# A change to a kernel

A Trainium2 kernel in raw Bass. Each change is traced through the code before it is run; then its result is given, and at the end why.

## The inputs

From the reference program:

~~~python
kernel_name = 'mk_xattn_ffn_d4_seqx_r4_2afb4a'
~~~

The reference program's inputs, by name, type and shape:

~~~text
x: float32 [16, 112, 256]
ctx_1024: float32 [16, 375, 256]
mask_1x1xSxS2_ik0: int32 [1, 1, 112, 375]
mask_SxS2_bk0: bool [112, 375]
L0_xattn_W_q: float32 [256, 256]
L0_xattn_b_q: float32 [256]
L0_xattn_W_k: float32 [256, 256]
L0_xattn_b_k: float32 [256]
L0_xattn_W_v: float32 [256, 256]
L0_xattn_b_v: float32 [256]
L0_xattn_W_o: float32 [256, 256]
L0_xattn_b_o: float32 [256]
L0_ffn_router_DE: float32 [256, 8]
L0_ffn_w1_eDF: float32 [8, 256, 704]
L0_ffn_w3_eDF: float32 [8, 256, 704]
L0_ffn_w2_eFD: float32 [8, 704, 256]
L0_ffn_ws1_DF: float32 [256, 704]
L0_ffn_ws3_DF: float32 [256, 704]
L0_ffn_ws2_FD: float32 [704, 256]
L1_xattn_Wq: float32 [256, 256]
L1_xattn_bq: float32 [256]
L1_xattn_Wk: float32 [256, 256]
L1_xattn_bk: float32 [256]
L1_xattn_Wv: float32 [256, 256]
L1_xattn_bv: float32 [256]
L1_ffn_gate_w: float32 [8, 256]
L1_ffn_W1: float32 [8, 384, 256]
L1_ffn_W2: float32 [8, 256, 192]
L1_ffn_Ws1: float32 [768, 256]
L1_ffn_Ws2: float32 [256, 384]
L2_xattn_Wq: float32 [1024, 256]
L2_xattn_Wk: float32 [1024, 256]
L2_xattn_Wv: float32 [1024, 256]
L2_xattn_Wo: float32 [256, 1024]
L2_xattn_bo: float32 [256]
L2_ffn_Wr: float32 [256, 8]
L2_ffn_br: float32 [8]
L2_ffn_W1: float32 [8, 256, 512]
L2_ffn_b1: float32 [8, 512]
L2_ffn_W2: float32 [8, 512, 256]
L2_ffn_b2: float32 [8, 256]
L3_xattn_Wq: float32 [256, 256]
L3_xattn_Wk: float32 [256, 256]
L3_xattn_Wv: float32 [256, 256]
L3_xattn_Wo: float32 [256, 256]
L3_ffn_router_w: float32 [8, 256]
L3_ffn_router_b: float32 [8]
L3_ffn_w1: float32 [8, 256, 1024]
L3_ffn_b1: float32 [8, 1024]
L3_ffn_w2: float32 [8, 1024, 256]
L3_ffn_b2: float32 [8, 256]
L3_ffn_gamma: float32 [256]
L3_ffn_beta: float32 [256]
~~~

## The kernel

This version passes the check below. Parts that the changes do not touch are left out, as marked.

~~~python
from contextlib import ExitStack
import concourse.bass as bass
import numpy as np
from concourse import mybir
F32 = mybir.dt.float32
F32R = mybir.dt.float32r
I32 = mybir.dt.int32
U8 = mybir.dt.uint8
U32 = mybir.dt.uint32
ALU = mybir.AluOpType
ACT = mybir.ActivationFunctionType
AX_X = mybir.AxisListType.X
P = 128
B = 16
S = 112
SK = 375
KT = 125
NKT = SK // KT
SKE = SK + SK % 2
D = 256
ND = D // P
E = 8
CHUNK = 4
NCH = B // CHUNK
TOK = CHUNK * S
EPS = 1e-5
BIG = 1e30
ATT = {
# ... lines 29 to 49 left out
PT_AT = after(PR_AT, 3 * SK)
QM_AT = after(PT_AT, 2 * NKT * S)
# ... lines 52 to 71 left out
class Att:
    def __init__(self, L, sems, before):
        a = ATT[L]
        self.L, self.H, self.dh = L, a["H"], a["dh"]
        self.a = a
        self.W = self.H * self.dh
        self.NO = self.W // P
# ... lines 79 to 82 left out
        self.masked = a["fill"] is not None
        self.stack = self.dh == 16
        self.halves = self.W == 1024
        self.lag, self.NR, self.NP = (3, 3, 8) if self.stack else (2, 3, 2) if self.halves else (2, 2, 2)
        self.together = 4 if self.stack else 2 if self.halves else 1
        self.banks = [5, 6, 7] if self.stack else [6, 7]
        self.GB = len(self.banks)
        self.QG = min(4, self.NO)
# ... lines 91 to 98 left out
        self.index = {s[1:5]: s[5] for s in self.gens}
        (self.gen_ready, self.scores, self.maxed, self.probs, self.pt_psum, self.pv, self.norm, self.chain, self.pt_sbuf,
         self.ctx_landed, self.gen_free) = (sems[k] for k in ATT_SEMS)
# ... lines 102 to 109 stand in the diff
        self.turns = []
        turned = [0, 0]
        for g in range(self.G):
# ... lines 113 to 116 left out
        self.b0 = [p.b0[k] + (len(range(k, p.NG, p.GB)) if k < p.GB else 0) for k in range(3)] if p else [0, 0, 0]
# ... lines 118 to 123 left out
    def on_vector(self, g):
        if self.H == 1:
            return 0
        return int(not self.stack or g % 8 in (1, 4, 7))
    def head(self, g):
        i = g % self.H
# ... lines 130 to 142 stand in the diff
        out = []
        if self.a["wo"]:
            out += [(gen("o"), self.NO * 0.43, norm + 2)]
# ... lines 146 to 163 left out
        H, G, lag = self.H, self.G, self.lag
# ... lines 165 to 249 left out
    def gen_index(self, kind, b, o=0, h=0):
        return self.index[(kind, b, o, h)]
ATT_SEMS = dict(
# ... lines 253 to 259 left out
    chain="attention_chain",
    pt_sbuf="probsT_in_sbuf",
    ctx_landed="ctx_landed",
    gen_free="product_evacuated",
# ... lines 264 to 267 left out
        self.L, self.F = L, f["F"]
# ... lines 269 to 287 left out
class Moe:
    def __init__(self, L, sem, sems, before):
        f = FFN[L]
        self.L, self.F, self.gated, self.K, self.NS = L, f["F"], f["gated"], f["K"], f["shared"]
# ... lines 292 to 300 left out
        self.padded = self.F % P != 0
        self.streamed = L == 0
        self.NX = NSLOT if self.streamed else 2 * NSLOT
        self.at = PLACE[L]
# ... lines 305 to 327 left out
        (self.x_stored, self.xT_ps, self.xT_sb, self.bhid, self.bact, self.bmid, self.mT_ps, self.mT_sb, self.bout,
         self.yb, self.gathered, self.shid, self.sact, self.smid, self.sout, self.sadded) = (sems[k] for k in MOE_SEMS)
        self.bx, self.ys, self.back = sems["bx"], sems["ys"], sems["back"]
# ... lines 331 to 352 left out
        self.fill = [range(lead + m * inner // self.M, lead + (m + 1) * inner // self.M) for m in range(self.M)]
# ... lines 354 to 364 left out
def build(nc, A):
    ctx = ExitStack()
    with ctx:
        sb = lambda name, shape, dt=F32: ctx.enter_context(nc.sbuf_tensor(name, shape, dt))
        sem = lambda name: ctx.enter_context(nc.semaphore(name))
        bank = [ctx.enter_context(nc.psum_tensor(f"bank{k}", [P, 512], F32)) for k in range(8)]
# ... lines 371 to 377 stand in the diff
        rstd = sb("rstd", [S, B])
        nmr = sb("nmr", [S, B])
        xn = sb("xn", [S, 2, 2, D])
        def within(at, name, shape, dt=F32):
            with nc.sbuf_tensor(f"below_{name}", [P, at], F32), nc.sbuf_tensor(name, shape, dt) as t:
                return t
        kS = within(KT_AT, "kS", [P, 2, 8 * SKE])
        qS = within(QM_AT, "qS", [P, 2, 16 * S])
        wH = within(WF_AT, "weight_halves", [P, 2, 2, ND * 1024], F32R)
        with nc.sbuf_tensor("ctx_halves", [P, 2, ND, SKE], F32R) as ctxH:
# ... lines 388 to 391 left out
        def part(at, n, rows=P):
            return arena[0:rows, at:at + n]
        ctxT = part(CTX_AT, 2 * ND * SKE).rearrange("p (b k t) -> p b k t", b=2, k=ND)
        kT = part(KT_AT, 2 * 8 * SKE).rearrange("p (b n) -> p b n", b=2)
        qm = part(QM_AT, 2 * 16 * S).rearrange("p (b n) -> p b n", b=2)
        V = part(V_AT, 2 * NKT * 1024, KT).rearrange("p (b n) -> p b n", b=2)
        sm = part(SM_AT, 2 * SK, S).rearrange("p (b t) -> p b t", b=2)
        pr = part(PR_AT, 3 * SK, S).rearrange("p (b t) -> p b t", b=3)
# ... lines 400 to 403 left out
        mx = sb("mx", [S, 3])
        sums = sb("sums", [S, 2, 16])
        rinv = sb("rinv", [S, 2, 16])
        maskf = sb("maskf", [S, SK])
        maskb = sb("maskb", [S, SK], U8)
        flag = sb("flag", [S, 2])
# ... lines 410 to 422 stand in the diff
        wF = part(WF_AT, 2 * SLOT1).rearrange("p (s n) -> p s n", s=2)
        hg = oT[:, 0:2 * 512].rearrange("p (b n) -> p b n", b=2)
# ... lines 425 to 451 left out
        maski = mid[0:S, 1, 0:SK].bitcast(I32)
# ... lines 453 to 459 left out
        consts = sem("constants_ready")
# ... lines 461 to 464 left out
        att_sems = {k: sem(v) for k, v in ATT_SEMS.items() if k not in ("pt_sbuf", "ctx_landed", "gen_free")}
        att_sems["pt_sbuf"] = [sem("probsT_by_scalar"), sem("probsT_by_vector")]
# ... lines 467 to 477 stand in the diff
        lowered = sem("l1a_lowest_ready")
        both_landed = [sem(f"l1a_ctx_landed{k}") for k in range(8)]
        att = []
        for L in range(4):
            att.append(Att(L, att_sems, att[-1] if att else None))
# ... lines 483 to 488 left out
        for L in range(3):
# ... lines 490 to 499 left out
        padded = sem("values_padded")
# ... lines 501 to 503 left out
        kTv = lambda t, b: kflat[:, b % t.NV * (2 * 8 * SKE // t.NV):][:, 0:t.NO * SK].rearrange("p (o t) -> p o t", t=SK)
# ... lines 505 to 507 left out
        ctxK = lambda b: part(KT_AT + b % 8 * ND * SKE, ND * SKE).rearrange("p (k t) -> p k t", k=ND)
# ... lines 509 to 512 left out
        pTb = lambda t, g: (pT8 if t.stack else pT)[:, g % t.NP, :]
# ... lines 514 to 524 left out
        def w_shared(f, q=0):
            at = f.at["shared"] + q * f.size
            n = ND * f.F
# ... lines 528 to 534 stand in the diff
        def finish(eng, n):
            eng.drain().then_inc(stage_done, 1)
            eng.wait_ge(stage_done, 3 * (n + 1))
        def ln_stats(dve, k, of):
# ... lines 539 to 547 left out
            dve.scalar_tensor_tensor(out=nmr[:, :], in0=mv[:, :, 0], scalar=-1.0, in1=rstd[:, :],
                                     op0=ALU.mult, op1=ALU.mult).then_inc(ln.dve, 1)
            dve.wait_ge(ln.dve, at + 2 * B + 2)
        def ln_std(act, k):
            act.wait_ge(ln.dve, ln.at(k) + 2 * B)
            act.activation(std[:, :], mv[:, :, 1], ACT.Sqrt, bias=epsc[0:S, :]).then_inc(ln.act, 1)
        def ln_vector(dve, k):
            ln_stats(dve, k, xb)
            for pair in range(B // 2):
                if pair >= 2 and k != 2:
                    dve.wait_ge(ln.ps, k // 2 * (B // 2) + pair - 1)
                for bb in range(2):
                    b = 2 * pair + bb
                    ins = dve.tensor_scalar(xnl(k, b), xb(b), rstd[:, b:b + 1], nmr[:, b:b + 1],
                                            ALU.mult, ALU.add)
                ins.then_inc(ln.xn, 1)
        def ln_scalar(act, k):
            ln_std(act, k)
            for pair in range(B // 2):
                act.wait_ge(ln.ps, k // 2 * (B // 2) + pair + 1)
                act.activation(xnT[:, :, pair * 2 * S:(pair + 1) * 2 * S],
                               bank[pair % 2][:, 0:ND * 2 * S].rearrange("p (k t) -> p k t", k=ND),
                               ACT.Copy).then_inc(ln.xT, 1)
        def fold_tensor(pe):
            wqT, wkT = w_att(1, 0), w_att(1, 1)
            bq, bk = (lambda e: biasA[:, 0, e:e + 1]), (lambda e: biasA[:, 1, e:e + 1])
# ... lines 574 to 579 left out
            for e in range(ND):
                pe.matmul(bank[3][0:S, 0:D], bk(e).broadcast_to([P, S]), wqT[:, e, :],
# ... lines 582 to 597 left out
        def shift_rows(pool):
            pool.wait_ge(folded_sb, 1)
            done = 0
            for c in range(NCH):
# ... lines 602 to 605 left out
                pool.tensor_tensor(products, rows1[:, four, :], key_shift.unsqueeze(1).broadcast_to([S, CHUNK, D]),
                                   ALU.mult).then_inc(shifted, 1)
# ... lines 608 to 660 left out
        def freed(eng, t, n):
            eng.wait_ge(t.gen_free[n % t.GB], t.b0[n % t.GB] + n // t.GB + 1)
        def freed_all(eng, t, kind, b):
            for k in range(t.GB):
                former = [s[5] for s in t.gens if s[1] == kind and s[2] == b and s[5] % t.GB == k]
# ... lines 666 to 670 left out
        def att_tensor(pe, t):
# ... lines 672 to 674 left out
            def gen(kind, b, o, h, n):
# ... lines 676 to 714 left out
                elif kind == "i" and t.stack:
                    pe.wait_ge(t.chain, t.ch0 + t.prep + (b + 1) * t.NC)
                    for j in range(t.NO):
                        m = pe.transpose(dst[:, j * S:(j + 1) * S], heads16[:, j * P:(j + 1) * P], ident[0:S, 0:S])
                elif kind == "i":
                    if o == 0:
                        pe.wait_ge(t.chain, t.ch0 + t.prep + (b + 1) * t.NC)
# ... lines 722 to 744 left out
            for s in t.plan:
                if s[0] == "gen":
                    gen(*s[1:])
                elif s[0] == "scores":
                    g = s[1]
                    b, h = g // H, t.head(g)
                    if h == 8 and t.stack:
                        pe.wait_ge(t.stacked8[b % 2], STACK_DMAS[1] * (b // 2 + 1))
                    if h == 0 and t.stack:
                        pe.wait_ge(t.stacked[b % 2], STACK_DMAS[0] * (b // 2 + 1))
# ... lines 755 to 774 left out
                elif s[0] == "turn":
# ... lines 776 to 779 left out
                    for k in range(NKT):
                        m = pe.transpose(bank[2 + g % 2][0:KT, k * S:(k + 1) * S],
                                         pr[:, g % t.NR, k * KT:(k + 1) * KT], ident[0:S, 0:S])
                    m.then_inc(t.pt_psum, 1)
                elif s[0] == "pv":
# ... lines 785 to 794 left out
                    for k in range(NKT):
                        for j in range(t.together):
                            flags = dict(start=(k == 0), stop=(k == NKT - 1), skip_group_check=True)
                            if t.stack:
# ... lines 799 to 818 left out
        def att_vector(dve, t):
            L, H, dh, per = t.L, t.H, t.dh, t.per
            n_chain = t.ch0
# ... lines 822 to 828 stand in the diff
                dve.tensor_reduce(flag[:, 0:1], sm[:, 0, :], AX_X, ALU.max).then_inc(t.chain, 1)
                dve.wait_ge(t.chain, n_chain + 3)
                if L == 0:
                    dve.reciprocal(flag[:, 1:2], flag[:, 0:1]).then_inc(t.chain, 1)
                else:
                    dve.tensor_scalar(flag[:, 1:2], flag[:, 0:1], 1e-9, None, ALU.max).then_inc(t.chain, 1)
                    dve.wait_ge(t.chain, n_chain + 4)
                    dve.reciprocal(flag[:, 1:2], flag[:, 1:2]).then_inc(t.chain, 1)
                n_chain += 4 if L == 0 else 5
                dve.wait_ge(t.chain, n_chain)
                dve.tensor_tensor(fac[:, :], flag[:, 0:1], flag[:, 1:2], ALU.mult).then_inc(t.chain, 1)
                n_chain += 1
                dve.wait_ge(t.chain, n_chain)
            if t.a["bo"]:
                dve.wait_ge(loaded["bias0"] if L == 0 else loaded["bo2"], 16 * (4 if L == 0 else 1))
                dve.tensor_tensor(x[:, :].rearrange("p (b d) -> p b d", d=D),
                                  x[:, :].rearrange("p (b d) -> p b d", d=D),
                                  boB[0:S, :].unsqueeze(1).broadcast_to([S, B, D]), ALU.add)\
                    .then_inc(t.chain, 1)
# ... lines 848 to 854 stand in the diff
            qscale = -t.a["scale"]
            def halve(upper, lower, of, n):
                dve.tensor_copy(upper, of).then_inc(t.halved, 1)
                dve.wait_ge(t.halved, n + 1)
                dve.tensor_tensor(lower, of, upper.bitcast(F32), ALU.subtract).then_inc(t.halved, 1)
# ... lines 860 to 862 left out
                    dve.wait_ge(t.gen_ready, values_done(t, b - 1))
                halve(ctxH[:, 0], ctxH[:, 1], ctxT[:, b % 2, :, :], 4 + 2 * b)
            if t.halves:
# ... lines 866 to 884 stand in the diff
                    freed(dve, t, n)
                    m = min(4, t.NO)
                    both = oT[:, o * S:(o + m) * S]
                    sums_of = bank[4][:, b % 2 * 2 * S:(b % 2 + 1) * 2 * S] if t.stack else bank[4 + o // 4][:, 0:4 * S]
                    ins = dve.tensor_tensor(both, sums_of, both, ALU.mult)
# ... lines 890 to 910 stand in the diff
                                            qscale, None, ALU.mult)
                elif kind == "v" and t.stack:
                    if b == 0 and o == 0:
                        dve.wait_ge(padded, 1)
                    ins = dve.tensor_tensor(pad_of(b, o), src[0:KT, 0:D].rearrange("p (j e d) -> p j e d", e=2, d=16),
                                            bvB[0:KT, :].rearrange("p (j e d) -> p j e d", e=2, d=16), ALU.add)
                elif kind == "o" and H == 1:
                    dve.wait_ge(bv_added, b // 2 + 1)
                    dve.wait_ge(t.chain, t.ch0 + b + 1)
                    ins = dve.scalar_tensor_tensor(out=xb(b), in0=src[0:S, 0:D], scalar=rinv[:, 0, b % 16:b % 16 + 1],
                                                   in1=xb(b), op0=ALU.mult, op1=ALU.add)
                elif kind == "o":
                    ins = dve.tensor_tensor(xb(b), src[0:S, 0:D], xb(b), ALU.add)
                else:
                    logits = src[0:S, 0:2 * E].rearrange("p (b e) -> p b e", e=E)
                    out = lgt[:, (b - 1) * E:(b + 1) * E].rearrange("p (b e) -> p b e", e=E)
                    if L == 2:
                        if b == 1:
                            dve.wait_ge(loaded["r2"], 32)
                        ins = dve.tensor_tensor(out, logits, brB[:, :].unsqueeze(1).broadcast_to([S, 2, E]), ALU.add)
                    else:
                        ins = dve.tensor_copy(out, logits)
                ins.then_inc(t.gen_free[n % t.GB], 1)
            def row_stats(b):
                freed(dve, t, t.gen_index("o", b))
                dve.bn_stats(stats[:, b, :], xb(b)).then_inc(ln.dve, 1)
            def row_norm(pair, i):
# ... lines 938 to 948 left out
                elif i == 3:
                    dve.wait_ge(rooted, L * (B // 2) + pair + 1)
                    ins = dve.scalar_tensor_tensor(out=nmr[:, two], in0=mv[:, two, 0], scalar=-1.0, in1=y,
                                                   op0=ALU.mult, op1=ALU.mult)
                else:
                    if t.moe and pair >= 2:
                        f = ffn[L]
                        dve.wait_ge(f.x_stored[pair % 2], f.x_stored0 + 16 * (pair // 2))
                        dve.wait_ge(t.gen_ready, t.g0 + t.gen_index("n", 2 * pair - 3) + 1)
                    for b in (2 * pair, 2 * pair + 1):
                        ins = dve.tensor_scalar(xnr(t, b), xb(b), rstd[:, b:b + 1], nmr[:, b:b + 1], ALU.mult, ALU.add)
# ... lines 960 to 962 left out
            def norm(b):
                c0 = n_chain + b * t.NC
                p = b % 2
                if H > 1:
                    dve.wait_ge(t.probs, t.h0 + (b + 1) * H)
                    dve.reciprocal(rinv[:, p, :], row_sum(t, b)).then_inc(t.chain, 1)
                    if t.stack:
                        dve.wait_ge(t.chain, c0 + 1)
                        dve.tensor_scalar(heads16.rearrange("p (h d) -> p h d", d=16),
                                          rinv[:, p, :].unsqueeze(2).broadcast_to([S, 16, 16]), fac[:, 0:1], None,
                                          ALU.mult).then_inc(t.chain, 1)
                    else:
                        dve.wait_ge(t.chain, c0 + 1)
                        dve.tensor_copy(on[:, :].rearrange("p (h d) -> p h d", d=dh),
                                        rinv[:, p, :].unsqueeze(2).broadcast_to([S, 16, dh])).then_inc(t.chain, 1)
                    return
                dve.wait_ge(t.probs, t.h0 + b + 1)
                dve.reciprocal(rinv[:, 0, b:b + 1], row_sum(t, b)).then_inc(t.chain, 1)
            for s in t.plan:
                if s[0] == "gen":
                    gen(*s[1:])
                elif s[0] == "scores":
                    g = s[1]
                    dve.wait_ge(t.scores, t.h0 + g + 1)
                    if g >= 2:
# ... lines 988 to 994 stand in the diff
                            .then_inc(lowered, 1)
                        dve.wait_ge(lowered, g + 1)
                        dve.wait_ge(shifted, (g // CHUNK + 1) * SHIFT_STEPS)
                        dve.tensor_scalar(mx[:, g % t.NR:g % t.NR + 1], lowest[:, g % t.NR:g % t.NR + 1],
                                          shift[:, g:g + 1], shift[:, g:g + 1], ALU.subtract, ALU.add)\
                            .then_inc(t.maxed, 1)
                    else:
                        dve.tensor_reduce(mx[:, g % t.NR:g % t.NR + 1], bank[g % 2][0:S, 0:SK], AX_X, ALU.min)\
                            .then_inc(t.maxed, 1)
                elif s[0] == "turn":
# ... lines 1005 to 1008 left out
                    if g >= t.NP:
                        dve.wait_ge(t.pv, t.h0 + g - t.NP + 1)
# ... lines 1011 to 1018 stand in the diff
                    row_stats(s[1])
                elif s[0] == "ln":
                    row_norm(s[1], s[2])
        def att_scalar(act, t):
            H = t.H
            if t.a["bk"]:
                act.wait_ge(loaded["bias0"], 64)
            def exponentials(g):
                b, h = g // H, t.head(g)
                act.wait_ge(t.maxed, t.h0 + g + 1)
                if g >= t.NR:
                    act.wait_ge(t.pt_psum, t.h0 + g - t.NR + 1)
                if H == 1 and b >= t.NS:
                    act.wait_ge(t.chain, t.ch0 + b - t.NS + 1)
                elif h == 0 and b >= t.NS:
                    act.wait_ge(t.norm, t.n0 + b - t.NS + 1)
                src = sm[:, g % 2, :] if t.masked else bank[g % 2][0:S, 0:SK]
                act.activation(pr[:, g % t.NR, :], src, ACT.Exp, bias=mx[:, g % t.NR:g % t.NR + 1], scale=-1.0,
                               accum_out=row_sum(t, b)[:, h:h + 1]).then_inc(t.probs, 1)
            def turned(g):
# ... lines 1039 to 1041 left out
                act.activation(pTb(t, g), bank[2 + g % 2][0:KT, 0:NKT * S], ACT.Copy).then_inc(t.pt_sbuf[0], 1)
            def summed_up(b):
                act.wait_ge(t.pv, t.h0 + b + 1)
                if b >= 2:
# ... lines 1046 to 1071 stand in the diff
                elif kind == "i":
                    m = min(4, t.NO)
                    ins = act.activation(oT[:, o * S:(o + m) * S], src[:, 0:m * S], ACT.Copy)
                else:
                    ins = act.activation(xnT[:, :, (b - 1) * S:(b + 1) * S],
                                         src[:, 0:ND * 2 * S].rearrange("p (k t) -> p k t", k=ND), ACT.Copy)
                ins.then_inc(t.gen_free[n % t.GB], 1)
# ... lines 1079 to 1091 left out
        def stack_sync(sp, t):
            def batch(b):
                p = b % 2
                spill = lambda a: a.rearrange("h (o p) t -> p h o t", p=P)
# ... lines 1096 to 1114 stand in the diff
                            .then_inc(t.stacked8[p] if o else t.stacked[p], 16)
            context(sp, t, 0)
            context(sp, t, 1)
# ... lines 1118 to 1133 left out
        def add_bv(pool):
            pool.wait_ge(stage_done, 3 * 4)
            for pair in range(B // 2):
                both = x[:, pair * 2 * D:(pair + 1) * 2 * D].rearrange("p (b d) -> p b d", d=D)
                pool.tensor_tensor(both, both, bvB[0:S, :].unsqueeze(1).broadcast_to([S, 2, D]), ALU.add)\
                    .then_inc(bv_added, 1)
        def add_beta(pool):
            pool.wait_ge(stage_done, 3 * 11)
            pool.wait_ge(loaded["gb"], 32)
            for pair in range(B // 2):
                both = x[:, pair * 2 * D:(pair + 1) * 2 * D].rearrange("p (b d) -> p b d", d=D)
                pool.tensor_tensor(both, both, gB[:, 1, :].unsqueeze(1).broadcast_to([S, 2, D]), ALU.add)\
# ... lines 1146 to 1151 left out
        def add_b2(pool, t, f):
            pool.wait_ge(f.w_landed, 16)
            for pair in range(B // 2):
                reciprocal_root(pool, t, pair)
                pool.wait_ge(t.gen_ready, t.g0 + t.gen_index("n", 2 * pair + 1) + 1)
                both = part(WF_AT + pair * 2 * D, 2 * D, S).rearrange("p (b d) -> p b d", d=D)
                pool.tensor_tensor(both, both, part(WF_AT + SLOT1 + f.at_b2, D, S).unsqueeze(1).broadcast_to([S, 2, D]),
                                   ALU.add).then_inc(b2_added, 1)
        def route(dve, f):
# ... lines 1161 to 1178 left out
            cnt, nb, end, base, cur = (small(k, E) for k in range(5))
# ... lines 1180 to 1210 left out
            src, into = tot, [before, rest, before, cum]
            for d, dst in zip((1, 2, 4, 8), into):
                tt(dst[:, d:, :], src[:, d:, :], src[:, :B - d, :], ALU.add)
                link(dve.tensor_copy(dst[:, :d, :], src[:, :d, :]))
                src = dst
# ... lines 1216 to 1246 left out
            for j in range(KB // 8):
                if j >= 2:
                    dve.wait_ge(f.r_hot_used, j - 1)
                tt(hot[j % 2], lane[:, :].unsqueeze(1).broadcast_to([S, 8, P]),
                   pos[:, j * 8:(j + 1) * 8].unsqueeze(2).broadcast_to([S, 8, P]), ALU.is_equal).then_inc(f.r_hot, 1)
# ... lines 1252 to 1272 left out
        def slot_where(f, part_=0):
# ... lines 1274 to 1314 left out
        def moe_sync(sp, f):
# ... lines 1316 to 1326 left out
            for c in range(NCH):
                for k in range(f.K):
                    row = 1 + k * B * S + c * TOK
# ... lines 1330 to 1332 left out
        def early_products(pool, f):
            for s in f.early:
                q, c, t = f.steps[s]
                w = f.tiles[t][1]
                if t == 0 and s:
                    former = x[:, (c - 1) * 2 * D:c * 2 * D]
                    pool.wait_ge(f.early_out, c)
                    pool.tensor_tensor(former, early_sums(c - 1), former, ALU.add).then_inc(f.sadded, 1)
# ... lines 1341 to 1343 left out
                pool.tensor_tensor(mid[0:w, s % 2, 0:2 * S], hg[0:w, s % 2, 256:256 + 2 * S], hg[0:w, s % 2, 0:2 * S],
                                   ALU.mult).then_inc(f.smid, 1)
# ... lines 1346 to 1512 left out
        def moe_scalar(act, f):
# ... lines 1514 to 1533 left out
            def result(n):
# ... lines 1535 to 1537 left out
                act.activation(yblk(n), bank[4 + n % 2][:, 0:D], ACT.Copy).then_inc(f.yb, 1)
# ... lines 1539 to 1545 left out
            def early(steps):
                for s in steps:
                    q, c, t = f.steps[s]
                    w = f.tiles[t][1]
                    if t == 0 and s:
# ... lines 1551 to 1553 left out
                        act.activation(early_sums(c - 1), bank[7][0:S, 0:2 * D], ACT.Copy).then_inc(f.early_out, 1)
# ... lines 1555 to 1583 left out
        def moe_vector(dve, f, into):
# ... lines 1585 to 1593 left out
            def middle(m):
# ... lines 1595 to 1600 left out
                if f.L == 0:
                    n = m // G
                    dve.scalar_tensor_tensor(out=mid_of(f, m)[:, 0:w], in0=bank[m % 2][:, w:2 * w],
                                             scalar=slot_gate[:, n:n + 1], in1=hg_of(f, m)[:, 0:w],
                                             op0=ALU.mult, op1=ALU.mult).then_inc(f.bmid, 1)
# ... lines 1606 to 1668 left out
        def collect(dve, f):
            back = [part(a, B * D, S) for a in f.at["back"]]
            done = 0
            for c in range(NCH):
                dve.wait_ge(f.back[c], f.back0 + 16 * f.K)
                for k in range(f.K):
                    for b in range(c * CHUNK, (c + 1) * CHUNK):
                        src = back[k][:, b * D:(b + 1) * D]
# ... lines 1677 to 1727 left out
        def shared_scalar(act, f):
            act.wait_ge(f.w_landed, 16)
            for s in range(NCH * f.NF):
# ... lines 1731 to 1734 left out
                act.activation(mid[0:w, s % 2, :], bank[s % 4][0:w, 0:TOK], ACT.Relu,
                               bias=wF[0:w, 1, f.at_b1 + t:f.at_b1 + t + 1]).then_inc(f.mid, 1)
# ... lines 1737 to 1744 left out
        def last_norm(dve, c, into):
# ... lines 1746 to 1761 left out
            for b in range(c * CHUNK, (c + 1) * CHUNK):
                dve.scalar_tensor_tensor(out=into(b), in0=into(b), scalar=mv[:, b, 0:1], in1=gB[:, 0, :],
                                         op0=ALU.subtract, op1=ALU.mult).then_inc(centred, 1)
            dve.wait_ge(rooted, 4 * (B // 2) + c + 1)
            dve.wait_ge(beta_added, min(B // 2, (c + 1) * CHUNK // 2))
            for b in range(c * CHUNK, (c + 1) * CHUNK):
                dve.wait_ge(centred, b + 1)
                dve.scalar_tensor_tensor(out=xb(b), in0=into(b), scalar=rstd[:, b:b + 1], in1=xb(b),
                                         op0=ALU.mult, op1=ALU.add).then_inc(fin, 1)
# ... lines 1771 to 1777 left out
        def _(sp):
# ... lines 1779 to 1782 left out
            sp.dma_start(maskb[:, :], A["mask3"].bitcast(U8).rearrange("(s k) -> s k", k=SK))\
                .then_inc(loaded["mask"], 16)
            sp.dma_start(biasA[:, 0, :], A["a0_bq"]).then_inc(loaded["bias0"], 16)
            sp.dma_start(biasA[:, 1, :], A["a0_bk"]).then_inc(loaded["bias0"], 16)
# ... lines 1787 to 1795 left out
            sp.dma_start(biasA[:, 0, :], A["a1_bq"]).then_inc(loaded["bias1"], 16)
            sp.dma_start(biasA[:, 1, :], A["a1_bk"]).then_inc(loaded["bias1"], 16)
# ... lines 1798 to 1826 left out
                sp.dma_start(A["out"][:, first:end, :],
                             x[:, first * D:end * D].rearrange("p (b d) -> p b d", d=D)).then_inc(stored, 16)
            sp.wait_ge(stored, 16 * len(pieces_out))
# ... lines 1830 to 1847 stand in the diff
            nc.gpsimd.tensor_copy(ramp[:, :], rampi[:, :]).then_inc(consts, 1)
            nc.gpsimd.tensor_scalar(down[:, :], rampi[:, 0:E], -1.0, float(E), ALU.mult, ALU.add)\
                .then_inc(consts, 1)
            nc.gpsimd.affine_select(out=ident[:, :], in_=ident[:, :], compare_op=ALU.not_equal, fill=1.0,
# ... lines 1852 to 1862 stand in the diff
                    add_bv(pool)
                if L < 3:
                    store_tokens(pool, att[L], f)
                    moe_gpsimd(pool, f)
# ... lines 1867 to 1878 stand in the diff
                att_tensor(pe, att[L])
                finish(pe, 3 * L + 1)
                ffn_tensor(pe, ffn[L])
                if L < 3:
# ... lines 1883 to 1889 stand in the diff
                att_scalar(act, att[L])
                finish(act, 3 * L + 1)
                ffn_scalar(act, ffn[L])
                if L < 3:
# ... lines 1894 to 1903 stand in the diff
                finish(dve, 3 * L)
                att_vector(dve, att[L])
                finish(dve, 3 * L + 1)
# ... lines 1907 to 1911 left out
def layout(inp):
# ... lines 1913 to 1915 left out
    every = lambda v, n: np.ascontiguousarray(np.broadcast_to(v, (n, v.shape[-1])))
    A["x"] = inp["x"].transpose(1, 0, 2)
    A["ctxT"] = np.pad(inp["ctx_1024"].transpose(0, 2, 1).reshape(B, ND, P, SK).transpose(0, 2, 1, 3),
                       ((0, 0), (0, 0), (0, 0), (0, SKE - SK)))
    A["ctxN"] = inp["ctx_1024"].reshape(B, NKT, KT, D).transpose(0, 2, 1, 3)
    A["mask0"] = inp["mask_1x1xSxS2_ik0"].reshape(S, SK)
# ... lines 1922 to 1929 left out
    for L, u in ((0, "_"), (1, "")):
# ... lines 1931 to 1941 left out
    biases = lambda b1, b2: (b1.reshape(len(b1), -1, P).transpose(0, 2, 1),
                             np.broadcast_to(b2[:, None], (len(b2), P, D)))
# ... lines 1944 to 1981 left out
~~~

## The check

Each version is built for the chip and then run in the instruction-level simulator with its race detector on. The run must end, and the outputs must be finite and agree with the reference within bounds. A version can fail by a data race, a semaphore race, a deadlock, NaN or inf, wrong values, a read of memory that it has not written, or a refusal by the build. The simulator fills memory that was never written with NaN and refuses most reads of bytes that still belong to an earlier tile.

## Change 1, to the kernel above

~~~diff
--- before.py
+++ after.py
@@ -102,8 +102,9 @@
         if self.halves:
             self.halved = sems["halved"]
         if self.stack:
-            self.spilled = sems[f"spilled{L}"]
-            self.split = sems[f"split{L}"]
+            self.spilled, self.upper = sems["spilled"], sems["upper"]
+            self.u0 = 3 * B if L else 0
+            self.s0 = 16 * B if L else 0
             self.stacked, self.stacked8 = sems[f"stacked{L}"], sems[f"stacked8{L}"]
         p = before
         self.h0 = p.h0 + p.G if p else 0
@@ -130,13 +131,13 @@
         if self.stack:
             return i // 8 * 8 + i % 4 * 2 + i // 4 % 2
         return i
+    def half_at(self, b, part):
+        return self.u0 + b * 3 + part + 1
     def proj(self, b):
         gen = lambda kind, o, h=0: ("gen", kind, b, o, h)
         q = [(gen("q", o), 0.45 * self.QG, 0) for o in range(0, self.NO, self.QG)]
         k = [(gen("k", o), 1.0 if self.halves else 1.26, 0) for o in range(self.NO)]
         v = [(gen("v", kt, h), 1.37 if self.halves else 0.86, 0) for kt in range(NKT) for h in range(self.VH)]
-        if self.stack:
-            return q + [(("split", b, 0), 0, 0), k[0], (("split", b, 1), 0, 0), k[1], (("split", b, 2), 0, 0)], v
         return ([(("ctx", b), 0, 0)] if self.halves else []) + q + k, v
     def late(self, b, norm):
         gen = lambda kind, o=0: ("gen", kind, b, o, 0)
@@ -371,7 +372,6 @@
         x = sb("x", [S, B * D])
         xnT = sb("xnT", [P, ND, B * S])
         ident = sb("ident", [P, P])
-        sel16 = sb("sel16", [P, 8])
         stats = sb("stats", [S, B, 6])
         mv = sb("mv", [S, B, 2])
         std = sb("std", [S, B])
@@ -410,13 +410,12 @@
         fac = sb("fac", [S, 1])
         wA = part(0, 4 * ND * D).rearrange("p (k n) -> p k n", k=4)
         w2A = part(W2A_AT, 4 * 2048).rearrange("p (k n) -> p k n", k=4)
-        sel2 = sb("sel2", [P, 2])
         wflat = w2A[:, :, :].rearrange("p k n -> p (k n)")
-        keys = wflat[:, 0:6 * SKE].rearrange("p (k o t) -> p k o t", k=3, o=2)
-        queries = wflat[:, 6 * SKE:6 * SKE + 12 * S].rearrange("p (k o t) -> p k o t", k=3, o=2)
+        keys = wflat[:, 0:4 * SKE].rearrange("p (k o t) -> p k o t", k=2, o=2)
+        queries = wflat[:, 4 * SKE:4 * SKE + 4 * S].rearrange("p (k o t) -> p k o t", k=2, o=2)
         STACK = 32
         NSTACK = P // STACK
-        STACK_DMAS = [2 * NSTACK * 16, NSTACK * 16]
+        STACK_DMAS = [3 * NSTACK * 16, NSTACK * 16]
         biasA = sb("biasA", [P, 3, ND])
         bvB = sb("bvB", [P, D])
         boB = sb("boB", [P, D])
@@ -467,11 +466,11 @@
         att_sems["ctx_landed"] = [sem(f"ctx_landed{k}") for k in range(2)]
         att_sems["gen_free"] = [sem(f"product_evacuated{k}") for k in range(3)]
         for L in (0, 3):
-            att_sems[f"spilled{L}"] = [sem(f"l{L}a_spilled{k}") for k in range(3)]
             att_sems[f"stacked8{L}"] = [sem(f"l{L}a_stacked8{k}") for k in range(2)]
-            att_sems[f"split{L}"] = sem(f"l{L}a_halves")
             att_sems[f"stacked{L}"] = [sem(f"l{L}a_stacked{k}") for k in range(2)]
         att_sems["halved"] = sem("l2a_halved")
+        att_sems["spilled"] = [sem(f"halves_spilled{k}") for k in range(3)]
+        att_sems["upper"] = sem("upper_halves")
         folded_ps, folded_sb = sem("l1a_folded_psum"), sem("l1a_folded_sbuf")
         shifted = sem("l1a_shift_steps")
         bv_added = sem("l1a_bv_added")
@@ -528,7 +527,7 @@
             up = [part(at + u * n, n).rearrange("p (k f) -> p k f", k=ND) for u in range(2)]
             return up, part(at + 2 * n, f.NF * D).rearrange("p (t n) -> p t n", n=D)
         khalves = [nc.dram_tensor(f"key_halves{o}", (2, P, SKE), F32).ap() for o in range(2)]
-        qhalves = nc.dram_tensor("query_halves", (2, 2 * P, 2 * S), F32).ap()
+        qhalves = nc.dram_tensor("query_halves", (2, 2 * P, S), F32).ap()
         xnd = [nc.dram_tensor(f"tokens{f.L}", (B * S, D), F32).ap() for f in ffn[:3]]
         acc = [nc.dram_tensor(f"results{f.L}", (1 + 2 * B * S + f.NB * P, D), F32).ap() for f in ffn[:3]]
         block = ctx.enter_context(nc.Block())
@@ -822,7 +821,7 @@
             if t.masked:
                 dve.wait_ge(loaded["mask"], 32)
                 m = maski if L == 0 else maskb
-                dve.tensor_scalar(maskf[:, :], m[:, :], 0.0, t.a["fill"], ALU.is_equal, ALU.mult)\
+                dve.tensor_scalar(maskf[:, :], m[:, :], 0.0, -t.a["fill"] / t.a["scale"], ALU.is_equal, ALU.mult)\
                     .then_inc(t.chain, 1)
                 dve.tensor_scalar(sm[:, 0, :], m[:, :], 0.0, None, ALU.not_equal).then_inc(t.chain, 1)
                 dve.wait_ge(t.chain, n_chain + 2)
@@ -848,7 +847,7 @@
                 n_chain += 1
                 dve.wait_ge(t.chain, n_chain)
             if t.stack:
-                dve.memset(keys[:, 0, :, SK:SKE], 0.0).then_inc(t.chain, 1)
+                dve.memset(keys[:, :, :, SK:SKE], 0.0).then_inc(t.chain, 1)
                 n_chain += 1
                 dve.wait_ge(t.chain, n_chain)
             assert n_chain == t.ch0 + t.prep
@@ -866,19 +865,25 @@
                 dve.wait_ge(loaded["w2"], 64)
                 for n in range(2):
                     halve(wH[:, n, 0, :], wH[:, n, 1, :], w2A[:, 1 + n, :], n * 2)
-            def split(b, part):
-                a = queries if part == 0 else keys[:, :, part - 1:part, :]
-                if part == 0:
-                    freed(dve, t, t.gen_index("q", b, 0))
+            def lower_half(b, part, src, free):
+                dve.wait_ge(t.upper, t.half_at(b, part))
+                if part == 0 and t.a["bq"]:
+                    for j in range(2):
+                        ins = dve.scalar_tensor_tensor(out=queries[:, 1, j, :].bitcast(F32R), in0=src[:, j * S:(j + 1) * S],
+                                                       scalar=biasA[:, 0, j:j + 1], in1=queries[:, 0, j, :],
+                                                       op0=ALU.add, op1=ALU.subtract)
+                elif part == 0:
+                    ins = dve.tensor_tensor(queries[:, 1, :, :].bitcast(F32R),
+                                            src[:, 0:2 * S].rearrange("p (o t) -> p o t", t=S), queries[:, 0, :, :],
+                                            ALU.subtract)
+                elif t.a["bk"]:
+                    ins = dve.scalar_tensor_tensor(out=keys[:, 1, part - 1, 0:SK].bitcast(F32R), in0=src[:, 0:SK],
+                                                   scalar=biasA[:, 1, part - 1:part], in1=keys[:, 0, part - 1, 0:SK],
+                                                   op0=ALU.add, op1=ALU.subtract)
                 else:
-                    freed(dve, t, t.gen_index("k", b, part - 1))
-                at = b * 6 + part * 2
-                if part and b:
-                    former, n = (t.stacked8, STACK_DMAS[1]) if part == 2 else (t.stacked, STACK_DMAS[0])
-                    dve.wait_ge(former[(b - 1) % 2], n * ((b - 1) // 2 + 1))
-                dve.tensor_copy(a[:, 1].bitcast(F32R), a[:, 0]).then_inc(t.split, 1)
-                dve.wait_ge(t.split, at + 1)
-                dve.tensor_tensor(a[:, 2].bitcast(F32R), a[:, 0], a[:, 1], ALU.subtract).then_inc(t.split, 1)
+                    ins = dve.tensor_tensor(keys[:, 1, part - 1, 0:SK].bitcast(F32R), src[:, 0:SK],
+                                            keys[:, 0, part - 1, 0:SK], ALU.subtract)
+                ins.then_inc(free, 1)
             def gen(kind, b, o, h, n):
                 src = bank[t.banks[n % t.GB]]
                 if kind == "i":
@@ -890,21 +895,12 @@
                     if o + m == t.NO:
                         ins.then_inc(t.norm, 1)
                     return
-                if kind in "kn" or (kind == "v" and not t.a["bv"]) or (kind == "q" and H == 1):
+                if kind == "n" or (kind == "k" and not t.stack) or (kind == "v" and not t.a["bv"]) or (kind == "q" and H == 1):
                     return
                 dve.wait_ge(t.gen_ready, t.g0 + n + 1)
-                if kind == "q" and t.stack:
-                    if b:
-                        dve.wait_ge(t.stacked[(b - 1) % 2], STACK_DMAS[0] * ((b - 1) // 2 + 1))
-                    by_parity = sel2[:, :].unsqueeze(2).broadcast_to([P, 2, S])
-                    for j in range(t.NO):
-                        out = queries[:, 0, j, :].rearrange("p (e s) -> p e s", e=2)
-                        q2 = src[:, j * S:(j + 1) * S].unsqueeze(1).broadcast_to([P, 2, S])
-                        if t.a["bq"]:
-                            ins = dve.scalar_tensor_tensor(out=out, in0=q2, scalar=biasA[:, 0, j:j + 1],
-                                                           in1=by_parity, op0=ALU.add, op1=ALU.mult)
-                        else:
-                            ins = dve.tensor_tensor(out, q2, by_parity, ALU.mult)
+                if kind in "qk" and t.stack:
+                    lower_half(b, 0 if kind == "q" else 1 + o, src, t.gen_free[n % t.GB])
+                    return
                 elif kind == "q":
                     ins = dve.tensor_scalar(qmv(t, b)[:, o:o + t.QG, :],
                                             src[:, 0:t.QG * S].rearrange("p (o t) -> p o t", t=S),
@@ -988,7 +984,7 @@
                         dve.wait_ge(t.probs, t.h0 + g - 1)
                     if t.masked:
                         dve.tensor_tensor_reduce(sm[:, g % 2, :], bank[g % 2][0:S, 0:SK], maskf[:, :],
-                                                 1.0, 3e38, ALU.add, ALU.min, mx[:, g % t.NR:g % t.NR + 1])\
+                                                 -t.a["scale"], 3e38, ALU.add, ALU.min, mx[:, g % t.NR:g % t.NR + 1])\
                             .then_inc(t.maxed, 1)
                     elif H == 1:
                         dve.tensor_reduce(lowest[:, g % t.NR:g % t.NR + 1], bank[g % 2][0:S, 0:SK], AX_X, ALU.min)\
@@ -1011,8 +1007,6 @@
                     dve.tensor_copy(pTb(t, g), bank[2 + g % 2][0:KT, 0:NKT * S]).then_inc(t.pt_sbuf[1], 1)
                 elif s[0] == "ctx":
                     halve_context(s[1])
-                elif s[0] == "split":
-                    split(s[1], s[2])
                 elif s[0] == "norm":
                     norm(s[1])
                 elif s[0] == "stats":
@@ -1046,26 +1040,38 @@
                     act.wait_ge(t.gen_ready, t.g0 + t.gen_index("o", b - 2) + 1)
                 act.activation(summedT(b), bank[4 + b % 2][:, 0:ND * S].rearrange("p (o t) -> p o t", t=S), ACT.Copy)\
                     .then_inc(t.norm, 1)
+            def upper_half(b, part, src):
+                if b:
+                    act.wait_ge(t.spilled[part], t.s0 + 16 * b)
+                if part == 0 and t.a["bq"]:
+                    for j in range(2):
+                        ins = act.activation(queries[:, 0, j, :].bitcast(F32R), src[:, j * S:(j + 1) * S], ACT.Identity,
+                                             bias=biasA[:, 0, j:j + 1])
+                elif part == 0:
+                    ins = act.activation(queries[:, 0, :, :].bitcast(F32R),
+                                         src[:, 0:2 * S].rearrange("p (o t) -> p o t", t=S), ACT.Copy)
+                elif t.a["bk"]:
+                    ins = act.activation(keys[:, 0, part - 1, 0:SK].bitcast(F32R), src[:, 0:SK], ACT.Identity,
+                                         bias=biasA[:, 1, part - 1:part])
+                else:
+                    ins = act.activation(keys[:, 0, part - 1, 0:SK].bitcast(F32R), src[:, 0:SK], ACT.Copy)
+                ins.then_inc(t.upper, 1)
             def gen(kind, b, o, h, n):
-                if kind in "or" or (kind == "q" and H > 1) or (kind == "v" and t.a["bv"]):
+                if kind in "or" or (kind == "q" and H > 1 and not t.stack) or (kind == "v" and t.a["bv"]):
                     return
                 src = bank[t.banks[n % t.GB]]
                 act.wait_ge(t.gen_ready, t.g0 + n + 1)
+                if kind in "qk" and t.stack:
+                    upper_half(b, 0 if kind == "q" else 1 + o, src)
+                    return
                 if kind == "q":
                     ins = act.activation(qall[:, o, b * S:b * S + TOK], src[:, 0:TOK], ACT.Identity,
                                          bias=folded[:, o:o + 1], scale=-t.a["scale"])
                 elif kind == "k":
-                    out = keys[:, 0, o, 0:SK] if t.stack else kTv(t, b)[:, o, :]
-                    if t.stack and b:
-                        former, m = (t.stacked8, STACK_DMAS[1]) if o else (t.stacked, STACK_DMAS[0])
-                        act.wait_ge(former[(b - 1) % 2], m * ((b - 1) // 2 + 1))
-                    if t.a["bk"]:
-                        ins = act.activation(out, src[:, 0:SK], ACT.Identity, bias=biasA[:, 1, o:o + 1])
-                    else:
-                        ins = act.activation(out, src[:, 0:SK], ACT.Copy)
+                    ins = act.activation(kTv(t, b)[:, o, :], src[:, 0:SK], ACT.Copy)
                 elif kind == "v" and t.stack:
                     if b == 0 and o == 0:
-                        act.wait_ge(padded, 2)
+                        act.wait_ge(padded, 3)
                     ins = act.activation(pad_of(b, o), src[0:KT, 0:D].rearrange("p (j e d) -> p j e d", e=2, d=16), ACT.Copy)
                 elif kind == "v":
                     ins = act.activation(Vv(t, b)[:, o, h * t.VW:(h + 1) * t.VW], src[0:KT, 0:t.VW], ACT.Copy)
@@ -1096,19 +1102,28 @@
                 pairs = "(g r) t -> r g t"
                 to_k = kS[:, p, :].rearrange("p (g t) -> p g t", t=SKE)
                 to_q = qS[:, p, :].rearrange("p (g t) -> p g t", t=2 * S)
-                sp.wait_ge(t.split, b * 6 + 2)
-                sp.dma_start(spill(qhalves), queries[:, 1:3]).then_inc(t.spilled[0], 16)
+                if b:
+                    sp.wait_ge(t.stacked[(b - 1) % 2], STACK_DMAS[0] * ((b - 1) // 2 + 1))
+                freed(sp, t, t.gen_index("q", b, 0))
+                sp.dma_start(spill(qhalves), queries[:, :]).then_inc(t.spilled[0], 16)
                 for o in range(2):
-                    sp.wait_ge(t.split, b * 6 + 4 + o * 2)
-                    sp.dma_start(spill(khalves[o]), keys[:, 1:3, o:o + 1, :]).then_inc(t.spilled[1 + o], 16)
+                    if b and o:
+                        sp.wait_ge(t.stacked8[(b - 1) % 2], STACK_DMAS[1] * ((b - 1) // 2 + 1))
+                    freed(sp, t, t.gen_index("k", b, o))
+                    sp.dma_start(spill(khalves[o]), keys[:, :, o:o + 1, :]).then_inc(t.spilled[1 + o], 16)
                     if o == 0:
                         if b >= 2:
                             sp.wait_ge(t.scores, t.h0 + (b - 1) * t.H)
-                        sp.wait_ge(t.spilled[0], b * 16 + 16)
+                        sp.wait_ge(t.spilled[0], t.s0 + b * 16 + 16)
+                        if b == 0:
+                            sp.wait_ge(padded, 4 if t.L else 2)
                         for part_ in range(NSTACK):
-                            sp.dma_start(to_q[part_ * STACK:(part_ + 1) * STACK],
-                                         qhalves[part_ // 2].rearrange(pairs, r=STACK)).then_inc(t.stacked[p], 16)
-                    sp.wait_ge(t.spilled[1 + o], b * 16 + 16)
+                            for e in range(2):
+                                row = part_ * STACK + e * 16
+                                sp.dma_start(to_q[row:row + 16, :, e * S:(e + 1) * S],
+                                             qhalves[part_ // 2].rearrange("(g e r) t -> e r g t", e=2, r=16)[e])\
+                                    .then_inc(t.stacked[p], 16)
+                    sp.wait_ge(t.spilled[1 + o], t.s0 + b * 16 + 16)
                     for part_ in range(NSTACK):
                         sp.dma_start(to_k[part_ * STACK:(part_ + 1) * STACK, o * NSTACK:(o + 1) * NSTACK, :],
                                      khalves[o][part_ % 2].rearrange(pairs, r=STACK))\
@@ -1830,18 +1845,18 @@
         @block.gpsimd
         def _(pool):
             pool.memset(part(V_AT, 2 * VPAD, KT), 0.0).then_inc(padded, 1)
+            pool.memset(part(QM_AT, 2 * 16 * S), 0.0).then_inc(padded, 1)
             nc.gpsimd.iota(lanei[:, :], pattern=[[1, P]], base=0, channel_multiplier=0).then_inc(consts, 1)
             nc.gpsimd.iota(sparei[:, :], pattern=[[P, max(BLOCKS)]], base=1 + 2 * B * S, channel_multiplier=1)                .then_inc(consts, 1)
             nc.gpsimd.iota(idi[:, :], pattern=[[S, 2 * B]], base=1, channel_multiplier=1).then_inc(consts, 1)
             nc.gpsimd.memset(ident[:, :], 0.0).then_inc(consts, 1)
             nc.gpsimd.memset(epsc[:, :], EPS).then_inc(consts, 1)
-            nc.gpsimd.memset(sel16[:, :], -ATT[0]["scale"]).then_inc(consts, 1)
             nc.gpsimd.memset(ones[:, :], 1.0).then_inc(consts, 1)
             nc.gpsimd.memset(root[:, :], -0.5).then_inc(consts, 1)
             nc.gpsimd.memset(tri[:, :], 1.0).then_inc(consts, 1)
             nc.gpsimd.iota(rampi[:, :], pattern=[[1, max(BLOCKS)]], base=0, channel_multiplier=0)\
                 .then_inc(consts, 1)
-            pool.wait_ge(consts, 10)
+            pool.wait_ge(consts, 9)
             nc.gpsimd.tensor_copy(lane[:, :], lanei[:, :]).then_inc(consts, 1)
             nc.gpsimd.tensor_copy(spare[:, :], sparei[:, :]).then_inc(consts, 1)
             nc.gpsimd.tensor_copy(idp1[:, :], idi[:, :]).then_inc(consts, 1)
@@ -1852,11 +1867,6 @@
                                     base=0, pattern=[[-1, P]], channel_multiplier=1).then_inc(consts, 1)
             nc.gpsimd.affine_select(out=tri[:, :], in_=tri[:, :], compare_op=ALU.is_ge, fill=0.0,
                                     base=-1, pattern=[[1, S]], channel_multiplier=-1).then_inc(consts, 1)
-            nc.gpsimd.affine_select(out=sel16[:, :], in_=sel16[:, :], compare_op=ALU.is_ge, fill=0.0,
-                                    base=0, pattern=[[-16, 8]], channel_multiplier=1).then_inc(consts, 1)
-            pool.wait_ge(consts, 18)
-            nc.gpsimd.affine_select(out=sel16[:, :], in_=sel16[:, :], compare_op=ALU.is_ge, fill=0.0,
-                                    base=15, pattern=[[16, 8]], channel_multiplier=-1).then_inc(consts, 1)
             for L, f in enumerate(ffn):
                 if L == 1:
                     shift_rows(pool)
@@ -1867,12 +1877,13 @@
                 else:
                     pool.wait_ge(stage_done, 3 * 9)
                     pool.memset(part(V_AT, 2 * VPAD, KT), 0.0).then_inc(padded, 1)
+                    pool.memset(part(QM_AT, 2 * 16 * S), 0.0).then_inc(padded, 1)
                     add_b2(pool, att[L], f)
                     add_beta(pool)
                     last_roots(pool)
         @block.tensor
         def _(pe):
-            pe.wait_ge(consts, 19)
+            pe.wait_ge(consts, 16)
             for L in range(4):
                 ln_tensor(pe, 2 * L)
                 finish(pe, 3 * L)
@@ -1883,7 +1894,7 @@
                     finish(pe, 3 * L + 2)
         @block.scalar
         def _(act):
-            act.wait_ge(consts, 19)
+            act.wait_ge(consts, 16)
             for L in range(4):
                 ln_scalar(act, 2 * L)
                 finish(act, 3 * L)
@@ -1894,10 +1905,7 @@
                     finish(act, 3 * L + 2)
         @block.vector
         def _(dve):
-            dve.wait_ge(consts, 19)
-            dve.tensor_reduce(sel2[:, :], sel16[:, :].rearrange("p (j e) -> p e j", e=2), AX_X, ALU.add)\
-                .then_inc(consts, 1)
-            dve.wait_ge(consts, 20)
+            dve.wait_ge(consts, 16)
             dve.wait_ge(loaded["x"], 16)
             for L in range(4):
                 ln_vector(dve, 2 * L)
~~~

### Trace

1. Hunks in order.
 - `Att.__init__`: `spilled` and new `upper` are shared by L0 and L3, with offsets `u0`, `s0`. `half_at` is added.
 - `proj`: the "split" entries go.
 - `sel16`, `sel2` go. `keys` and `queries` shrink to two halves. `STACK_DMAS[0]` becomes 3*4*16 = 192.
 - `qhalves` becomes (2, 256, 112).
 - `maskf` is scaled by `-fill/scale`. The pad memset covers both halves of `keys`.
 - DVE `split` becomes `lower_half`; `gen` on DVE routes q and k there. `tensor_tensor_reduce` gets scale `-scale`.
 - ACT gains `upper_half`; its `padded` wait becomes 3.
 - `stack_sync`: new waits; eight q loads of 16 rows.
 - Pool: a memset of the QM region twice; `consts` counts fall.

2. `consts`. Before `wait_ge(consts, 9)`: lanei, sparei, idi, ident, epsc, ones, root, tri, rampi make 9. After it: lane, spare, idp1, ramp, down, and two `affine_select` make 7. The total is 16, which the tensor, scalar and vector waits ask for. The second select of `sel16` and its wait at 18 left together. Closed.

3. `padded`. Pool increments: V memset 1, QM memset 2, then at L3 V 3, QM 4. DVE's `v` at L0 asks 1, SP at L0 asks 2, ACT's `v` asks 3, SP at L3 asks `4 if t.L`. Only Pool increments it, in its FIFO. A wait for 3 comes after L3's V memset. The numbers agree.

4. Layout of q. `queries` is [128, 2, 2, 112]; `spill` turns the DRAM tensor "h (o p) t" into p h o t, the same shape. Row o*128+p holds head o*8+p//16. The load splits rows as "(g e r)" with 8, 2, 16; `[e]` gives [16, 8, 112], and `to_q[row:row+16, :, e*S:(e+1)*S]` is [16, 8, 112] with row = part_*32 + e*16. For part_ 3, e 1: rows 112 to 127, columns 112 to 223, from half 3//2 = 1. So each head occupies its own 16 rows of a 32-row pair and its own columns. The other 16 rows were zero by `by_parity`; now nothing but the memset supplies them.

5. Are those zero bytes written before PE reads them? `part(QM_AT, 2 * 16 * S)` is 3584 columns on 128 partitions, and `qS = within(QM_AT, "qS", [P, 2, 16 * S])` is the same number. The memset goes under the arena's name and the read under qS. `within` puts qS behind a tensor of QM_AT columns; the arena's own line and `after` are left out, so equality of base and alignment cannot be fully shown. `qm` is the arena view of the same place and the design treats them as one. Ordering: memset, `padded`, SP's wait at b = 0, loads, `stacked`, PE. Batch 1's slot comes later in SP's order. All later loads write the same quarter pattern, so the zeros survive 16 batches. L1 and L2 may overwrite through `qm`; Pool memsets again after `stage_done, 3 * 9`, when PE, ACT and DVE drained L2's last stage. What else sits near QM in the L3 norm stage is in omitted lines.

6. Semaphore totals for loads: per batch, 8 q DMAs plus 4 k DMAs on `stacked[p]` = 12*16 = 192 = `STACK_DMAS[0]`; `stacked8` gets 4*16 = 64. PE's wait `192*(b//2+1)` is met only by the full set. b = 15: 192*8 = 1536 on slot 1, from eight odd batches. Right.

7. Hand-over ACT to DVE. `upper` counts q, k0, k1 per batch: b = 0 gives 1, 2, 3; b = 7 gives 22 to 24; b = 15 gives 46 to 48; L3 begins at 49 with `u0` = 48. `QG` = min(4, 2) = 2, so there is one q gen; two k gens follow in `q + k`. One engine increments, in plan order. Could DVE's `wait_ge(t.upper, ...)` and ACT wait on each other? ACT's earlier plan items need DVE items earlier in the plan (`maxed`). ACT's loop lines are omitted, but nothing printed makes ACT need a later DVE item.

8. Reuse of `queries` and `keys`. ACT at b waits `spilled[part] >= s0 + 16*b`, i.e. the spill of b-1 landed. That spill was issued after `freed(sp, ...)`, incremented by DVE's `lower_half`, which had read the upper half. So ACT overwrites only after both readers. DVE's write of the lower half follows `upper`, so it follows the spill too. At b = 0 of L3, s0 = 256 equals L0's 16 spills. One spill per semaphore is in flight at a time, which satisfies the Trainium skill's DMA page on sharing a semaphore.

9. DRAM reuse. `qhalves` and `khalves[0]` of b-1 are read by DMAs that count on `stacked`; SP waits their full count before the new q spill, and this also precedes the k0 spill. `khalves[1]` is guarded by `stacked8` at `if b and o`. Reads after writes wait `spilled`. qS and kS slots wait `scores >= h0 + (b-1)*H`, all of batch b-2. No cycle: those scores do not need batch b, and ACT's old wait on `stacked` of b-1 was stricter than the new one.

10. PSUM. Both engines read bank 5, 6 or 7. The Trainium skill's PSUM page calls two engines in one bank × quadrant at once a collision, even two reads. DVE reads after `upper`, which ACT's last instruction carries; for two-part q the increment is on the second activation and ACT is in order. `gen_free` comes from DVE last, so PE reuses the bank after both.

11. Operands. `scalar_tensor_tensor` takes PSUM `src`, an SBUF bias column and SBUF upper half: one PSUM tensor input, allowed. Outputs go to SBUF, element-aligned. ACT reads `biasA[:, 0]` at L0 after `bias0` at 64, the wait under `bk`. Pad columns: DVE's memset now writes both halves, waited on `chain`, before any `lower_half`, so the spill of all SKE columns reads written bytes.

12. Values. Old: q carried -scale, then `+ fill*[m==0]`. New: (qk - fill/scale*[m==0]) times -scale = -scale*qk + fill*[m==0], provided the instruction multiplies after the add. If it multiplied `in0` first, masked columns would get -fill/scale and values would be wrong. The Trainium skill does not say. The two edits fit only the first reading; a `fill` of 1e30 over a scale near 0.25 would stay finite. The `fill` values themselves are omitted. Upper and lower halves sum to src plus bias as before.

13. Weighing. No printed line yields a fault. The riskiest new access is PE's read of the never-loaded rows of qS, closed by `sp.wait_ge(padded, 4 if t.L else 2)`; residual doubts are the arena's other tenants and the order of the scale in the reduce. The forecast is a pass; wrong values would be the next likeliest outcome.

Verdict before the run: it passes the check (chance of passing: 79 in 100).

### Result

The version read memory that it had not written, or went out of bounds.

~~~text
RuntimeError: Attempt to read data for sbuf tensor qS (id: 18) accessed memory that's potentially conflicting with
  - arena (line 369, 
~~~

## Trying a fix

The message, cut after `line 369, `, says that a read through `qS` met bytes still held by `arena`. `qS` and `part(QM_AT, 2 * 16 * S)` are two names for one region, and change 1 zeroes it through the arena's name. Each q load then writes, through `qS`, 16 rows by one S-column block per head pair: half of the 32 rows by 2 * S columns. The other half is still the arena's when the scores matmuls, likely the reader, take whole operands. Before the change the loads wrote all of `qS`. Step 5 saw both names but asked only whether the addresses agree. The zeros have to be written as `qS`; further loads of zeros would cost DMAs and new counts. The L3 memset has the same slip.

~~~diff
--- before.py
+++ after.py
@@ -1846,5 +1846,5 @@
         def _(pool):
             pool.memset(part(V_AT, 2 * VPAD, KT), 0.0).then_inc(padded, 1)
-            pool.memset(part(QM_AT, 2 * 16 * S), 0.0).then_inc(padded, 1)
+            pool.memset(qS[:, :, :], 0.0).then_inc(padded, 1)
             nc.gpsimd.iota(lanei[:, :], pattern=[[1, P]], base=0, channel_multiplier=0).then_inc(consts, 1)
             nc.gpsimd.iota(sparei[:, :], pattern=[[P, max(BLOCKS)]], base=1 + 2 * B * S, channel_multiplier=1)                .then_inc(consts, 1)
@@ -1878,5 +1878,5 @@
                     pool.wait_ge(stage_done, 3 * 9)
                     pool.memset(part(V_AT, 2 * VPAD, KT), 0.0).then_inc(padded, 1)
-                    pool.memset(part(QM_AT, 2 * 16 * S), 0.0).then_inc(padded, 1)
+                    pool.memset(qS[:, :, :], 0.0).then_inc(padded, 1)
                     add_b2(pool, att[L], f)
                     add_beta(pool)
~~~

Both memsets now write the zeros under the name that the matmuls read, so the unloaded quarters belong to `qS` at L0 and again at L3 after L1 and L2 used the region as `qm`. Element count, `padded` counts and waits stay as they were. The remaining risk is a fault that the early stop hid: another tenant of the region in left-out lines, the scale order in the masked reduce, or a race later on. A pass is more likely than not. Chance of passing: 77 in 100.

The patched version passed the check.

The pass bears out the ownership cause; the operands of the scores matmuls stand in left-out lines, no run tested either memset alone, and the patched version was not run on a chip. If both names share a base, the same zeros reach the same bytes in the same order, so the patch mainly quiets the check and gives up nothing. Loads of zeros through `to_q` were the other place. "Each q load" is wrong for "half of the 32 rows by 2 * S": one load fills a quarter, two fill half. "Asked only whether the addresses agree" is wrong: step 5 also traced "Ordering". That L1 used the region as `qm` is not shown: where `H == 1`, q goes to `qall`, whose place is left out.

## Why change 1 failed

The deciding rule is in the check's text: most reads of bytes that "still belong to an earlier tile" are refused, whatever values they hold. Before the change, `by_parity` put the zeros into `queries`, and the loads carried them into all 32 rows under the name that is read. On a chip the bytes would likely be the same zeros under either name; the arena's placement is left out.

The trace in hindsight. Step 5 reached the place: "The memset goes under the arena's name and the read under qS." It then treated the alias as harmless, saying that "the design treats them as one" and tracing the order, and step 13 closed it with `sp.wait_ge(padded, 4 if t.L else 2)`. That wait orders the zeros before the loads; it does not make them writes of `qS`, so step 13's "No printed line yields a fault" is false. The signs were printed: `within(QM_AT, "qS", ...)`, the arena-based `part`, and the loads' `row:row+16` with `e*S:(e+1)*S`.

Step 12's doubt about the order of scale and add concerns lines that the patched version keeps, and it passed there in the simulator. The counts of steps 2, 3 and 6 hold on recounting: `consts` 16, `padded` 1 to 4, `stacked` 12*16 = 192.

To carry over. When two tensors are placed on the same bytes, check that the bytes read through one of them were last written through that one, a clear under partial writes included; a semaphore orders the writes but does not satisfy this simulator's ownership check.
